# A change to a kernel

A Trainium2 kernel in Tile for eight cores. Each change is traced through the code before it is run; then its result is given, and at the end why.

## The inputs

From the reference program:

~~~python
kernel_name = 'mk_adaln_d1_jaxref_r8_700f6c'
~~~

The reference program's inputs, by name, type and shape, before any split over the cores:

~~~text
L0_attn_hidden_states: bfloat16 [4, 1024, 128]
L0_attn_Wqkv: bfloat16 [384, 128]
L0_attn_bqkv: bfloat16 [384]
L0_attn_Wd: bfloat16 [128, 128]
L0_attn_bd: bfloat16 [128]
L0_ffn_Wq: bfloat16 [512, 128]
L0_ffn_keys: bfloat16 [4, 128, 2, 64]
L0_ffn_down_embed: bfloat16 [2048, 128]
L0_ffn_up_embed: bfloat16 [2048, 128]
L0_ffn_Wg: bfloat16 [512, 128]
L0_ffn_Wu: bfloat16 [512, 128]
L0_ffn_Wd: bfloat16 [128, 512]
L0_c: bfloat16 [4, 128]
L0_wmod: bfloat16 [128, 768]
~~~

## The kernel

This version passes the check below. Parts that the changes do not touch are left out, as marked.

~~~python
import math
import numpy as np
import ml_dtypes
import concourse.bass as bass
import concourse.tile as tile
from concourse import mybir
from concourse.kernels.custom_comms.mesh import tile_mesh_allgather_device, tile_mesh_alltoall_device
BF = mybir.dt.bfloat16
F32 = mybir.dt.float32
U32 = mybir.dt.uint32
Alu = mybir.AluOpType
Act = mybir.ActivationFunctionType
AX = mybir.AxisListType
GRP = [list(range(8))]
# ... lines 15 to 17 left out
def _consts():
# ... lines 19 to 21 left out
    def put(name, arr):
        nonlocal pos
        a = np.zeros((128, arr.shape[1]), np.float32)
        a[: arr.shape[0]] = arr
        cols[name] = (pos, arr.shape[1])
        parts.append(a)
        pos += arr.shape[1]
    put("ident", np.eye(128))
    loc = np.arange(128) % 32
    put("maskL", (np.arange(32)[None] < loc[:, None]).astype(np.float32))
    put("bones", np.repeat(np.eye(4), 32, 0))
    put("eye32", (np.arange(32)[None] == loc[:, None]).astype(np.float32))
    put("iota", np.tile(np.arange(128, dtype=np.float32)[None], (128, 1)))
    put("oneB", np.stack([(np.arange(128) // 32 == b) for b in range(4)]).astype(np.float32))
    c14 = np.zeros((128, 4))
    c14[14::32, 2:4] = 1.0
    put("c14", c14)
    nq = np.zeros((128, 32))
    nk = np.zeros((128, 32))
    for hh in range(4):
        for f in (0, 1, 2, 3, 4, 5, 6, 7, 12, 13):
            nq[32 * hh + f, hh] = 1
        for f in (0, 1, 2, 3, 4, 5, 6, 7, 8, 9):
            nk[32 * hh + f, hh] = 1
    put("nq", nq)
    put("nk", nk)
    put("cmask", np.where(np.arange(128)[None] > np.arange(128)[:, None], -1e30, 0.0))
    t = np.arange(1024, dtype=np.float32)
    C, S = np.cos(t), np.sin(t)
    Tq = np.zeros((128, 1024))
    Tk = np.zeros((128, 1024))
    sc = 8.0 ** -0.5
    for hh in range(4):
        o = 32 * hh
        Tq[o : o + 2] = C
        Tq[o + 2 : o + 8] = 1
        Tq[o + 8 : o + 10] = C
# ... lines 59 to 62 left out
        Tk[o : o + 2] = C
# ... lines 64 to 66 left out
        Tk[o + 10 : o + 12] = C
# ... lines 68 to 72 left out
    cb = np.concatenate(parts, 1)
    qf = list(range(8)) + [0, 1, 1, 0, 1, 0]
    kf = list(range(8)) + [1, 0, 0, 1, 1, 0]
    arr = np.zeros((2, 128, 576), np.float32)
    for half in range(2):
        for g in range(2):
            for hh in range(4):
                head = half * 8 + hh * 2 + g
                for f in range(14):
                    arr[half, head * 8 + qf[f], g * 128 + hh * 32 + f] = 1
                    arr[half, head * 8 + kf[f], 256 + g * 128 + hh * 32 + f] = 1
# ... lines 84 to 87 left out
def kernel(tc, ins, outs):
# ... lines 89 to 98 left out
    def mm(o, l, r, start=True, stop=True, **k):
        return nc.tensor.matmul(o, l, r, start=start, stop=stop, skip_group_check=True, **k)
    sp_cm = tc.sbuf_pool(name="main", bufs=1)
# ... lines 102 to 112 left out
    rla = tc.sbuf_pool(name="rolla", bufs=2)
    ra = rla.__enter__()
    rl = tc.sbuf_pool(name="roll", bufs=2)
    rp = rl.__enter__()
    x_sb = rp.tile([128, 8, 128], BF, name="x_sb", tag="SW")
    xn = rp.tile([128, 8, 128], BF, name="xn", tag="SW")
    down_n = rp.tile([128, 16, 128], BF, name="down_n", tag="Q", bufs=1)
    stg = rp.tile([128, 32, 128], BF, name="stg", tag="Y", bufs=1)
    wq_n, keys_n, wg_n, wu_n, wdf_n = (stg[:, 4 * k : 4 * k + 4, :] for k in range(5))
    up_n = sp.tile([128, 16, 128], BF, name="up_n")
    def C(name, rows=128, a=0, n=None):
        p, w = CC[name]
        return cb[0:rows, p + a : p + a + (w if n is None else n)]
# ... lines 126 to 147 left out
    nc.sync.dma_start(out=wdf_n, in_=ins["L0_ffn_Wd"].rearrange("d (n k) -> d n k", k=128))
    ident = C("ident")
    iota = C("iota")
    hT = sp.tile([128, 1024], BF, name="hT")
    QF = [sp.tile([128, 1024], BF, name=f"QF{g}") for g in range(2)]
    KF = [sp.tile([128, 1024], BF, name=f"KF{g}") for g in range(2)]
    AV = [sp.tile([128, 64], BF, name=f"AV{i}") for i in range(8)]
    Ep = sp.tile([128, 4, 8, 2, 32], BF, name="Ep")
    dInit = sp.tile([128, 8, 72], BF, name="dInit")
    ones = sp.tile([128, 1], BF, name="ones")
    nc.vector.memset(ones[:], 1.0)
    ones1 = sp.tile([1, 128], BF, name="ones1")
    nc.vector.memset(ones1[:], 1.0)
    nhalf = sp.tile([128, 8], F32, name="nhalf")
    nc.gpsimd.memset(nhalf[:], -0.5)
    send = [sp.tile([64, 8, 32], BF, name=f"send{t}") for t in range(4)]
    recv = [sp.tile([64, 8, 32], BF, name=f"recv{t}") for t in range(4)]
    modv = sp.tile([128, 2], F32, name="modv")
    MOD = sp.tile([128, 512], F32, name="MOD")
    wdT = sp.tile([64, 2, 128], BF, name="wdT")
    BIAS = sp.tile([128, 128], F32, name="BIAS")
    fl3 = lambda t: t.rearrange("p a b -> p (a b)")
    def silu_small(dst, src, shape, tagn):
        th = sp.tile(shape, F32, name="th" + tagn)
        nc.scalar.activation(th[:], src, Act.Tanh, scale=0.5)
        nc.vector.tensor_scalar(th[:], th[:], 1.0, 0.5, Alu.add, Alu.mult)
# ... lines 174 to 180 stand in the diff
        return pp.tile(list(shape), dt, name=nm, tag="TF")
    def TU(nm="TU", shape=(128, 8, 32), dt=F32):
        return pp.tile(list(shape), dt, name=nm, tag="TU")
    def RAt(nm="RA", shape=(128, 128), dt=F32):
        return pp.tile(list(shape), dt, name=nm, tag="RA")
    def Wt(nm="w", shape=(128, 512), dt=F32):
        tag = "w"
        if not state["att"]:
            state["n"] += 1
            tag = ("w", "TF", "TU", "RA")[state["n"] % 4]
        return pp.tile(list(shape), dt, name=nm, tag=tag)
    scown = sp.tile([128, 1], BF, name="scown")
    st = sp.tile([128, 8, 6], F32, name="st")
    mv = sp.tile([128, 8, 2], F32, name="mv")
    rstd = sp.tile([128, 8], F32, name="rstd")
    WA = sp.tile([128, 576], BF, name="WA")
    BA = sp.tile([128, 4], F32, name="BA")
    prod = sp.tile([128, 2, 512], BF, name="prod")
# ... lines 199 to 204 stand in the diff
            nc.vector.bn_stats(st[:, n, :], x_sb[:, n, :])
        for n in ns:
            nc.vector.bn_aggr(mv[:, n, :], st[:, n, :])
        r = slice(c * 4, c * 4 + 4)
        nc.vector.tensor_scalar(rstd[:, r], mv[:, r, 1], 1e-5, None, Alu.add)
        gate["pool"] = nc.gpsimd.tensor_tensor(rstd[:, r], rstd[:, r], nhalf[:, r], Alu.pow)
    stats(0)
    silu_small(scown[:], cown[:], [128, 1], "a")
    mps = TU("mps", (128, 2))
    mm(mps[:, 0:1], wmod[:, 0:128], scown[:])
    mm(mps[:, 1:2], wmod[:, 128:256], scown[:], start=False)
    nc.vector.tensor_copy(modv[:, 0:1], mps[:, 0:1])
    nc.vector.tensor_scalar(modv[:, 1:2], mps[:, 1:2], 1.0, None, Alu.add)
    wps = Wt("wps")
    mm(wps[:, 0:256], wqkv[:, 0, :], arr[:, 0:256])
    mm(wps[:, 256:512], wqkv[:, 1, :], arr[:, 256:512], start=False)
    nc.scalar.copy(WA[:, 0:512], wps[:])
    wps2 = Wt("wps2")
    mm(wps2[:, 0:64], wqkv[:, 2, :], arr[:, 512:576])
    nc.scalar.copy(WA[:, 512:576], wps2[:, 0:64])
    bps = RAt("bps")
    for o in range(4):
        mm(bps[:, o : o + 1], arr[:, o * 128 : o * 128 + 128], bqkv[:, o // 2 : o // 2 + 1], start=(o == 0))
    nc.vector.tensor_tensor(BA[:], bps[:, 0:4], C("c14"), Alu.add)
    stats(1)
    def lnorm(c):
        tp = (TF, TU)[c]("tp", (128, 512), BF)
        for n in range(c * 4, c * 4 + 4):
            gate["dve"] = nc.vector.tensor_scalar(xn[:, n, :], x_sb[:, n, :], mv[:, n, 0:1], rstd[:, n : n + 1], Alu.subtract, Alu.mult)
            gate["pe"] = nc.tensor.transpose(tp[:, (n % 4) * 128 : (n % 4) * 128 + 128], xn[:, n, :], ident)
# ... lines 235 to 260 stand in the diff
            nc.vector.tensor_tensor(prod[:, g, :], QF[g][:, cs], KF[g][:, cs], Alu.mult)
            for i in range(4):
                k = i * 128
# ... lines 264 to 269 stand in the diff
            dE[:, r, :].unsqueeze(3).to_broadcast([128, 4, 8, 8]),
            Alu.mult,
        )
# ... lines 273 to 289 stand in the diff
        mm(row[0:1, :], nmb[:], ident)
        rs = sp.tile([1, 128], F32, name="nrs")
        nc.vector.tensor_copy(rs[:], row[0:1, :])
        pr = sp.tile([1, 64], F32, name="npr")
        nc.vector.tensor_tensor(pr[:], rs[:, 0:64], rs[:, 64:128], Alu.mult)
        pm1 = sp.tile([1, 1], F32, name="npm")
        nc.vector.reduce_max(pm1[:], pr[:], axis=AX.X)
        fl = sp.tile([1, 1], mybir.dt.int32, name="nfl")
        nc.vector.tensor_scalar(fl[:], pm1[:], 1000000.0, None, Alu.min)
        rv = nc.values_load(fl[0:1, 0:1], engines=[mybir.EngineType.PE, mybir.EngineType.DVE], min_val=0, max_val=1000000)
        with tc.If(rv > 5625):
            mt = [rp.tile([128, 128], BF, name=f"mt{g}", tag="SW") for g in range(2)]
            for g in range(2):
                nc.vector.memset(mt[g][:], 0.0)
            t2 = rp.tile([128, 128], F32, name="gt", tag="XB", bufs=1)
            m2 = sp.tile([128, 2], F32, name="m2")
            for i in range(8):
                qs = slice(i * 128, i * 128 + 128)
                for g in range(2):
                    for hh in range(4):
                        r = slice(32 * hh, 32 * hh + NF)
                        s_ = S4("sg")
                        sv = s_[:, 0:2, :].rearrange("p a b -> p (a b)")
                        n = (i + 1) * 128
                        for a in range(0, n, 512):
                            w = min(512, n - a)
                            mm(sv[:, a : a + w], QF[g][r, qs], KF[g][r, a : a + w])
                        nc.vector.tensor_tensor(t2[:], sv[:, n - 128 : n], C("cmask"), Alu.add)
                        nc.vector.reduce_max(m2[:, 0:1], t2[:], axis=AX.X)
                        if i:
                            nc.vector.reduce_max(m2[:, 1:2], sv[:, 0 : n - 128], axis=AX.X)
                            nc.vector.tensor_tensor(m2[:, 0:1], m2[:, 0:1], m2[:, 1:2], Alu.max)
                        nc.vector.tensor_scalar(mt[g][:, 32 * hh + 14 : 32 * hh + 15], m2[:, 0:1], -1.0, None, Alu.mult)
                    mp = RAt("mp")
                    mm(mp[:], mt[g][:], ident)
                    nc.vector.tensor_tensor(QF[g][:, qs], QF[g][:, qs], mp[:], Alu.add)
    def packed(c):
        ep = S4("ep")
        for i in range(4):
            for g in range(2):
                for hh in range(4):
                    r = slice(32 * hh, 32 * hh + NF)
                    for s in range(4):
# ... lines 333 to 338 stand in the diff
            )
            epv = Ep[:, hp * 2 : hp * 2 + 2, c * 4 : c * 4 + 4]
            nc.gpsimd.tensor_scalar(epv, epv, 1e38, None, Alu.min)
        yield 1
    ETs, TPs, done = {}, {}, set()
    def scores(i):
        ETs[i] = ET = ra.tile([128, i + 1, 8, 128], BF, name=f"ET{i}", tag=f"ET{i % 4}", bufs=1)
        qs = slice(i * 128, i * 128 + 128)
        for j0 in range(0, i + 1, 4):
            nj = min(4, i + 1 - j0)
            for g in range(2):
                s4 = S4("s_")
                for jj in range(nj):
                    for hh in range(4):
# ... lines 353 to 363 stand in the diff
            yield 1
        ET = ETs[i]
        PT = (TF, TU)[i % 2]
        EpL = ra.tile([128, 4, 2, 32], BF, name="EpL")
        nc.gpsimd.tensor_tensor(
            EpL[:], Ep[:, :, i, :, :], C("maskL").unsqueeze(1).to_broadcast([128, 8, 32]).rearrange("p (a b) d -> p a b d", a=4), Alu.mult
        )
        dZ = ra.tile([128, 8], F32, name="dZ")
        nc.vector.reduce_sum(dZ[:], EpL[:].rearrange("p a b d -> p (a b) d"), axis=AX.X)
        nc.gpsimd.tensor_tensor(dInit[:, i, 64:72], dZ[:], dE[:, i, :], Alu.add)
        Z = PT("Z", (128, 8))
        mm(Z[:], ident, dInit[:, i, 64:72])
        for j in range(i):
            for h in range(8):
                mm(Z[:, h : h + 1], ET[:, j, h, :], ones[:, 0:1], start=False)
# ... lines 379 to 419 stand in the diff
                mm(RA[:, h * 8 : h * 8 + 8], ET[:, j, h, :], AV[j][:, h * 8 : h * 8 + 8], start=False)
        for s in range(4):
            r = slice(32 * s, 32 * s + 32)
            if s:
                for h in range(8):
                    mm(RA[r, h * 8 : h * 8 + 8], ET[0 : 32 * s, i, h, 32 * s : 32 * s + 32], AV[i][0 : 32 * s, h * 8 : h * 8 + 8], start=False)
            R = ra.tile([128, 64], BF, name="R")
            nc.vector.tensor_tensor(
                R[r, :].rearrange("p (h c) -> p h c", c=8),
                RA[r, 0:64].rearrange("p (h c) -> p h c", c=8),
                Zi[r, :].unsqueeze(2).to_broadcast([32, 8, 8]),
                Alu.mult,
            )
            yield 1
            for h in range(8):
# ... lines 435 to 443 stand in the diff
        for _ in g:
            pass
    keysT = sp.tile([128, 4, 128], BF, name="keysT")
    downT = sp.tile([128, 16, 128], BF, name="downT")
    wgT = sp.tile([128, 4, 128], BF, name="wgT")
    wuT = sp.tile([128, 4, 128], BF, name="wuT")
    wdfT = sp.tile([128, 4, 128], BF, name="wdfT")
    wdfull = sp.tile([128, 128], BF, name="wdfull")
    Wc = sp.tile([128, 1024], BF, name="Wc")
    bvb = sp.tile([128, 128], BF, name="bvb")
# ... lines 454 to 459 stand in the diff
        scr = sp.tile([4, 128], F32, name="scr")
        nc.vector.tensor_copy(sc3[:, 0, :], sc4[:])
        nc.vector.tensor_tensor(scr[:], sc4[:], sc3[:, 0, :], Alu.subtract)
        nc.vector.tensor_copy(sc3[:, 1, :], scr[:])
        nc.vector.tensor_tensor(scr[:], scr[:], sc3[:, 1, :], Alu.subtract)
        nc.vector.tensor_copy(sc3[:, 2, :], scr[:])
        tq = Wt("tq", (128, 3, 4), BF)
        for n in range(3):
            nc.tensor.transpose(tq[:, n, :], sc3[:, n, :], ident[0:4, 0:4])
# ... lines 469 to 474 stand in the diff
            for n in range(3):
# ... lines 476 to 481 stand in the diff
        for src, dst in ((256, 0), (640, 384)):
            nc.scalar.activation(mabs[:], mods[:, src : src + 128], Act.Abs)
            nc.gpsimd.tensor_scalar(sgn[:], mods[:, src : src + 128], 0.0, 2.0, Alu.is_ge, Alu.mult)
            nc.gpsimd.tensor_scalar(sgn[:], sgn[:], -1.0, None, Alu.add)
            nc.gpsimd.tensor_scalar(mabs[:], mabs[:], 0.25, None, Alu.max)
            nc.gpsimd.tensor_tensor(mexp[:, dst : dst + 128], sgn[:], mabs[:], Alu.mult)
# ... lines 488 to 499 stand in the diff
                nc.tensor.transpose(t1[:, n * 128 : n * 128 + 128], sr, ident)
            nc.scalar.copy(dst, t1[:, 0 : len(srcs) * 128])
# ... lines 502 to 515 stand in the diff
        nc.tensor.transpose(t1[0:64, 256:384], wd_n[:, 64:128], ident)
# ... lines 517 to 522 stand in the diff
                r = slice(64 * p, 64 * p + 64)
# ... lines 524 to 529 stand in the diff
        mm(bp[:, 0:128], ones1[:], bd[:], start=False)
# ... lines 531 to 550 stand in the diff
        nc.vector.bn_stats(st2[:], xo[:])
# ... lines 552 to 680 stand in the diff
                G.rearrange("p (q a x) -> p q a x", a=4, x=16),
# ... lines 682 to 695 stand in the diff
        tile_mesh_allgather_device(tc, every[:], ob[:], "R p f -> S p R f", replica_groups=GRP)
        for b in range(4):
            nc.sync.dma_start(out=out[b, 256 * t : 256 * t + 256, :].rearrange("(r u) d -> u r d", u=32), in_=every[32 * b : 32 * b + 32, :, :])
        yield 1
    class Lane:
        def __init__(self, gens):
            self.q, self.w = list(gens), 0
        def step(self):
            if self.w > 1:
                self.w -= 1
                return
            while self.q:
                try:
                    self.w = next(self.q[0])
                    return
                except StopIteration:
                    self.q.pop(0)
        def finish(self):
            while self.q:
                self.w = 0
                self.step()
    def early():
        yield from packed(1)
        yield from scores(1)
        yield from scores(2)
# ... lines 721 to 738 stand in the diff
            tl[1].step()
            sl[0].step()
            sl[1].step()
        for i in range(8):
            if i + 3 < 8:
                sl[0].q.append(scores(i + 3))
                tl[(i + 3) % 2].q.append(tphase(i + 3))
            for _ in chain(i):
                tl[0].step()
                tl[1].step()
                sl[0].step()
                sl[1].step()
                for l in back:
                    l.step()
            while i + 1 < 8 and i + 1 not in TPs:
                tl[0].step()
                tl[1].step()
                sl[0].step()
                sl[1].step()
            if i in (1, 3, 5):
                if i == 1:
                    sl[1].finish()
                lane = Lane([ffn(i // 2)])
                lane.w = 4
                back.append(lane)
    state["att"] = False
    for l in back:
        l.finish()
    run(ffn(3))
    for cm in (pcm, rl, rla, sp_cm):
        cm.__exit__(None, None, None)
~~~

## The check

Each version is built for the chip and then run in the instruction-level simulator with its race detector on. The run must end, and the outputs must be finite and agree with the reference within bounds. A version can fail by a data race, a semaphore race, a deadlock, NaN or inf, wrong values, a read of memory that it has not written, or a refusal by the build. The simulator fills memory that was never written with NaN and refuses most reads of bytes that still belong to an earlier tile. Tile gives a tile its slot at its first write; tiles of one tag take their slots in the order in which the code first writes them, while other ready work may be reordered; a deadlock over slots is found when the kernel is built.

## Change 1, to the kernel above

~~~diff
--- before.py
+++ after.py
@@ -174,7 +174,7 @@
         nc.vector.tensor_tensor(dst, th[:], src, Alu.mult)
     pcm = tc.psum_pool(name="ps", bufs=1)
     pp = pcm.__enter__()
-    state = {"att": True, "n": 0}
+    state = {"att": True, "n": 0, "busy": False}
     def S4(nm="S"):
         return pp.tile([128, 4, 512], F32, name=nm, tag="S")
     def TF(nm="TF", shape=(128, 8, 64), dt=F32):
@@ -199,6 +199,7 @@
     dE = sp.tile([128, 8, 8], F32, name="dE")
     Vs = sp.tile([128, 64, 8], F32, name="Vs")
     gate = {}
+    sqs = []
     def stats(c):
         ns = range(c * 4, c * 4 + 4)
         for n in ns:
@@ -235,26 +236,40 @@
         gate["act"] = nc.scalar.activation(hT[:, c * 512 : c * 512 + 512], tp[:], Act.Identity, bias=modv[:, 0:1], scale=modv[:, 1:2])
     def feats(c):
         cs = slice(c * 512, c * 512 + 512)
-        fps = S4("fp")
+        fps = S4("fp") if c == 0 else None
+        alt = (TF, TU, RAt, Wt)
+        sq4 = rp.tile([128, 4, 512], BF, name="sq4", tag=("XB", "SW")[c], bufs=1 + c)
         for g in range(2):
             for a, (F, T) in enumerate(((QF, "Tq"), (KF, "Tk"))):
                 o = a * 2 + g
-                if o != 0:
-                    yield 1
-                fp = fps[:, o, :]
+                fp = fps[:, o, :] if c == 0 else alt[o]("fp", (128, 512))[:]
                 mm(fp, WA[:, o * 128 : o * 128 + 128], hT[:, cs])
                 if a == 0:
                     nc.vector.scalar_tensor_tensor(F[g][:, cs], fp, BA[:, o : o + 1], C(T)[:, cs], Alu.add, Alu.mult)
                 else:
-                    fa = rp.tile([128, 512], BF, name="fa")
+                    fa = rp.tile([128, 512], BF, name="fa", bufs=3)
                     nc.scalar.activation(fa[:], fp, Act.Identity, bias=BA[:, o : o + 1])
                     nc.vector.tensor_tensor(F[g][:, cs], fa[:], C(T)[:, cs], Alu.mult)
+                k = a * 2 + g
+                sq = sq4[:, k, :]
+                if a == 0:
+                    nc.scalar.activation(sq, F[g][:, cs], Act.Square)
+                else:
+                    nc.vector.tensor_tensor(sq, F[g][:, cs], F[g][:, cs], Alu.mult)
+                sqs.append((k, c, sq))
     def diagv(c):
+        while state["busy"]:
+            yield 1
+        state["busy"] = True
         vp = Wt("vp", (128, 4, 64))
         for n in range(4):
             mm(vp[:, n, :], hT[:, (c * 4 + n) * 128 : (c * 4 + n) * 128 + 128], WA[:, 512:576], start=(n == 0))
         nc.scalar.copy(fl3(Vs[:, c * 32 : c * 32 + 32, :]), fl3(vp[:]))
-        yield 1
+        state["busy"] = False
+        yield 1
+        while state["busy"]:
+            yield 1
+        state["busy"] = True
         dg = Wt("dg", (128, 32))
         for g in range(2):
             cs = slice(c * 512, c * 512 + 512)
@@ -264,6 +279,7 @@
                 mm(dg[:, i * 8 + g : i * 8 + 8 : 2], prod[:, g, k : k + 128], C("bones"), start=(g == 0 and i == 0))
         r = slice(c * 4, c * 4 + 4)
         nc.scalar.activation(fl3(dE[:, r, :]), dg[:], Act.Exp)
+        state["busy"] = False
         nc.vector.tensor_tensor(
             dInit[:, r, 0:64].rearrange("p i (h c) -> p i h c", c=8),
             Vs[:, c * 32 : c * 32 + 32, :].rearrange("p (i h) c -> p i h c", i=4),
@@ -273,17 +289,11 @@
         yield 1
     def guard():
         nm = sp.tile([128, 2], F32, name="nm")
-        nps = [TF("np0", (128, 512)), TU("np1", (128, 512))]
-        for k, src in enumerate((QF[0], QF[1], KF[0], KF[1])):
-            sq = rp.tile([128, 1024], BF, name="sq", tag="SW")
-            if k % 2:
-                nc.scalar.activation(sq[:], src[:], Act.Square)
-            else:
-                nc.vector.tensor_tensor(sq[:], src[:], src[:], Alu.mult)
-            for c in range(2):
-                mm(nps[c][32 * k : 32 * k + 32, :], C("nq" if k < 2 else "nk"), sq[:, c * 512 : c * 512 + 512])
+        np_ = S4("np")
+        for k, c, sq in sqs:
+            mm(np_[32 * k : 32 * k + 32, c, :], C("nq" if k < 2 else "nk"), sq)
         for c in range(2):
-            nc.vector.tensor_reduce(nm[:, c : c + 1], nps[c][:], axis=AX.X, op=Alu.max)
+            nc.vector.tensor_reduce(nm[:, c : c + 1], np_[:, c, :], axis=AX.X, op=Alu.max)
         nmb = sp.tile([128, 1], BF, name="nmb")
         nc.vector.tensor_tensor(nmb[:], nm[:, 0:1], nm[:, 1:2], Alu.max)
         row = RAt("nrow")
@@ -333,6 +343,7 @@
                         sl = slice((c * 4 + i) * 128 + 32 * s, (c * 4 + i) * 128 + 32 * s + 32)
                         o = (i * 2 + g) * 32
                         mm(ep[32 * s : 32 * s + 32, hh, o : o + 32], QF[g][r, sl], KF[g][r, sl], start=(i == 0 and g == 0))
+        yield 1
         for hp in range(2):
             nc.scalar.activation(
                 Ep[:, hp * 2 : hp * 2 + 2, c * 4 : c * 4 + 4].rearrange("p h b c d -> p h (b c d)"), ep[:, hp * 2 : hp * 2 + 2, 0:256], Act.Exp
@@ -353,11 +364,14 @@
                         r = slice(32 * hh, 32 * hh + NF)
                         js = slice((j0 + jj) * 128, (j0 + jj) * 128 + 128)
                         mm(s4[:, hh, jj * 128 : jj * 128 + 128], KF[g][r, js], QF[g][r, qs], start=(jj == 0))
+                yield 1
                 for hh in range(4):
                     nc.scalar.activation(
                         ET[:, j0 : j0 + nj, hh * 2 + g, :], s4[:, hh, 0 : nj * 128].rearrange("p (j q) -> p j q", q=128), Act.Exp
                     )
-                yield 1 if nj < 3 else 3
+                    if hh == 1 and nj > 2:
+                        yield 1
+                yield 1
         done.add(i)
     def tphase(i):
         while i not in done:
@@ -379,41 +393,57 @@
         for s in range(1, 4):
             for h in range(8):
                 mm(Z[32 * s : 32 * s + 32, h : h + 1], ET[0 : 32 * s, i, h, 32 * s : 32 * s + 32], ones[0 : 32 * s, 0:1], start=False)
-        yield 2
+        yield 1
         Zi = ra.tile([128, 8], F32, name="Zi", bufs=4)
         nc.vector.reciprocal(Zi[:], Z[:])
         F = ra.tile([128, 8, 32], BF, name="F0")
         FT = ra.tile([128, 8, 32], BF, name="FT0")
         nc.gpsimd.tensor_tensor(F[:], EpL[:].rearrange("p a b d -> p (a b) d"), Zi[:].unsqueeze(2).to_broadcast([128, 8, 32]), Alu.mult)
+        yield 1
         nc.vector.transpose(fl3(FT[:]), fl3(F[:]))
         FTT = ra.tile([128, 8, 64], BF, name="FTT1")
         nc.gpsimd.tensor_tensor(FTT[:, :, 32:64], FT[:], C("eye32").unsqueeze(1).to_broadcast([128, 8, 32]), Alu.add)
+        yield 2
         NT, cur = FT, F
         for k in range(1, 6):
-            lo, hi = (0 if k < 5 else 32), (32 if k == 1 else 64)
             pa = PT("pa", (128, 8, 64))
             for h in range(8):
                 for s in range(4):
                     r = slice(32 * s, 32 * s + 32)
-                    rhs = NT[r, h, :] if k == 1 else FTT[r, h, lo:hi]
-                    mm(pa[r, h, lo:hi], cur[r, h, :], rhs, start=(h == 0))
+                    if k == 1:
+                        mm(pa[r, h, 0:32], cur[r, h, :], NT[r, h, :], start=(h == 0))
+                        mm(pa[r, h, 32:64], NT[r, h, :], cur[r, h, :], start=False)
+                    elif k < 4:
+                        mm(pa[r, h, :], cur[r, h, :], FTT[r, h, :], start=(h == 0))
+                    else:
+                        mm(pa[r, h, 32:64], cur[r, h, :], FTT[r, h, 32:64], start=(h == 0))
+                        if k == 4:
+                            mm(pa[r, h, 0:32], FTT[r, h, 0:32], cur[r, h, :], start=False)
+            yield 1
             if k == 5:
                 TT = ra.tile([128, 8, 32], BF, name="T5", bufs=4)
                 nc.vector.tensor_tensor(TT[:], pa[:, :, 32:64], FTT[:, :, 32:64], Alu.add)
                 break
             new = ra.tile([128, 8, 64], BF, name=f"FTT{k + 1}") if k > 1 else FTT
             nxt = ra.tile([128, 8, 32], BF, name=f"F{k}")
-            nc.scalar.copy(new[:, :, 0:32], pa[:, :, 0:32])
-            nc.vector.transpose(nxt[:], new[:, :, 0:32])
-            if k > 1:
+            if k == 4:
+                nc.scalar.copy(nxt[:], pa[:, :, 0:32])
+            else:
+                nc.scalar.copy(new[:, :, 0:32], pa[:, :, 0:32])
+            if k == 1:
+                nc.scalar.copy(nxt[:], pa[:, :, 32:64])
+            else:
                 nc.vector.tensor_tensor(new[:, :, 32:64], pa[:, :, 32:64], FTT[:, :, 32:64], Alu.add)
+            yield 1
+            if k in (2, 3):
+                nc.vector.transpose(nxt[:], new[:, :, 0:32])
+                yield 1
             FTT, cur = new, nxt
-            yield 2
         TPs[i] = TT, Zi
         yield 1
     def chain(i):
         ET, (TT, Zi) = ETs[i], TPs[i]
-        RA = RAt("RA", (128, 128))
+        RA = RAt("RA", (128, 256))
         mm(RA[:, 0:64], ident, dInit[:, i, 0:64])
         for j in range(i):
             for h in range(8):
@@ -435,9 +465,8 @@
                 mm(RA[r, 64 + h * 8 : 72 + h * 8], TT[r, h, :], R[r, h * 8 : h * 8 + 8], start=(h == 0))
             nc.vector.tensor_copy(AV[i][r, :], RA[r, 64:128])
             yield 1
-        at = Wt("at")
-        mm(at[0:64, 0:128], AV[i][:], ident)
-        nc.vector.tensor_copy(fl3(send[i // 2][:, (i % 2) * 4 : (i % 2) * 4 + 4, :]), at[0:64, 0:128])
+        mm(RA[0:64, 128:256], AV[i][:], ident)
+        nc.vector.tensor_copy(fl3(send[i // 2][:, (i % 2) * 4 : (i % 2) * 4 + 4, :]), RA[0:64, 128:256])
         if i % 2 == 1:
             tile_mesh_alltoall_device(tc, recv[i // 2][:], send[i // 2][:], replica_groups=GRP)
     def run(g):
@@ -454,6 +483,8 @@
     xb = sp.tile([128, 4, 128], F32, name="xb")
     gaT, sbT, cbT, gbT = (MOD[:, k * 128 : k * 128 + 128] for k in range(4))
     def prep():
+        while state["busy"]:
+            yield 1
         sc4 = sp.tile([4, 128], F32, name="sc4")
         silu_small(sc4[:], call[:], [4, 128], "b")
         sc3 = sp.tile([4, 3, 128], BF, name="sc3")
@@ -469,6 +500,8 @@
         scT = sp.tile([128, 3, 4], BF, name="scT")
         nc.vector.tensor_copy(scT[:], tq[:])
         yield 1
+        while state["busy"]:
+            yield 1
         mods = sp.tile([4, 768], F32, name="mods")
         for c, (lo, hi) in enumerate(((0, 512), (512, 768))):
             m4 = Wt("m4")
@@ -476,6 +509,8 @@
                 mm(m4[0:4, 0 : hi - lo], scT[:, n, :], wmod[:, lo:hi], start=(n == 0), stop=(n == 2))
             nc.scalar.copy(mods[:, lo:hi], m4[0:4, 0 : hi - lo])
             yield 1
+            while state["busy"]:
+                yield 1
         mexp = sp.tile([4, 512], F32, name="mexp")
         mabs = sp.tile([4, 128], F32, name="mabs")
         sgn = sp.tile([4, 128], F32, name="sgn")
@@ -488,12 +523,16 @@
         nc.gpsimd.tensor_copy(mexp[:, 128:256], mods[:, 384:512])
         nc.gpsimd.tensor_scalar(mexp[:, 256:384], mods[:, 512:640], 1.0, None, Alu.add)
         yield 3
+        while state["busy"]:
+            yield 1
         oneB = sp.tile([4, 128], F32, name="oneB")
         nc.gpsimd.tensor_copy(oneB[:], C("oneB", 4))
         me = Wt("me")
         mm(me[:], oneB[:], mexp[:])
         nc.scalar.copy(MOD[:], me[:])
         yield 1
+        while state["busy"]:
+            yield 1
         def tgrp(dst, srcs):
             t1 = Wt("t1", (128, 1024), BF)
             for n, sr in enumerate(srcs):
@@ -502,14 +541,24 @@
         for a in range(4):
             tgrp(fl3(downT[:, a * 4 : a * 4 + 4, :]), [down_n[:, a * 4 + n, :] for n in range(4)])
             yield 1
+            while state["busy"]:
+                yield 1
         tgrp(fl3(keysT[:]), [keys_n[:, n, :] for n in range(4)])
         yield 1
+        while state["busy"]:
+            yield 1
         tgrp(fl3(wgT[:]), [wg_n[:, n, :] for n in range(4)])
         yield 1
+        while state["busy"]:
+            yield 1
         tgrp(fl3(wuT[:]), [wu_n[:, n, :] for n in range(4)])
         yield 1
+        while state["busy"]:
+            yield 1
         tgrp(fl3(wdfT[:]), [wdf_n[:, n, :] for n in range(4)])
         yield 1
+        while state["busy"]:
+            yield 1
         t1 = Wt("t1", (128, 1024), BF)
         nc.tensor.transpose(t1[:, 0:128], wd_n[:], ident)
         nc.tensor.transpose(t1[0:64, 128:256], wd_n[:, 0:64], ident)
@@ -517,6 +566,8 @@
         nc.scalar.copy(wdfull[:], t1[:, 0:128])
         nc.scalar.copy(fl3(wdT[:]), t1[0:64, 128:384])
         yield 1
+        while state["busy"]:
+            yield 1
         for p in range(2):
             wcp = Wt("wcp")
             for h in range(4):
@@ -524,6 +575,8 @@
                 mm(wcp[:, h * 128 : h * 128 + 128], wq_n[r, h, :], keysT[r, h, :], start=(h == 0))
             nc.scalar.copy(Wc[:, p * 512 : p * 512 + 512], wcp[:])
             yield 1
+            while state["busy"]:
+                yield 1
         nc.gpsimd.tensor_copy(bvb[:], bqkv[:, 2:3].to_broadcast([128, 128]))
         bp = Wt("bp")
         mm(bp[:, 0:128], bvb[:], wdfull[:], stop=False)
@@ -531,20 +584,28 @@
         nc.vector.tensor_tensor(BIAS[:], bp[:, 0:128], gaT, Alu.mult)
         nc.gpsimd.tensor_tensor(xb[:], xres[:], BIAS[:].unsqueeze(1).to_broadcast([128, 4, 128]), Alu.add)
         yield 1
+        while state["busy"]:
+            yield 1
     with tc.issue_after(gate["pool"].ins):
         iotaY = sp.tile([128, 128, 32], BF, name="iotaY")
         nc.gpsimd.tensor_copy(iotaY[:], iota.unsqueeze(2).to_broadcast([128, 128, 32]))
     def ffn(t):
         W = Wt
-        tanh = t < 2
-        xo = rp.tile([128, 128], F32, name="xo")
+        tanh = t < 3
+        xo = rp.tile([128, 128], F32, name="xo", bufs=3)
         rc = rp.tile([64, 2, 128], BF, name="rc")
         nc.gpsimd.tensor_copy(rc[:].rearrange("p h (b u) -> p h b u", u=32), recv[t][:].rearrange("p (b h) u -> p h b u", h=2))
+        while state["busy"] and state["att"]:
+            yield 1
+        state["busy"] = True
         ap_ = W("ap_")
         for hf in range(2):
             mm(ap_[:, 0:128], rc[:, hf, :], wdT[:, hf, :], start=(hf == 0), stop=(hf == 1))
+        yield 1
         nc.vector.tensor_tensor(xo[:], ap_[:, 0:128], gaT, Alu.mult)
+        state["busy"] = False
         nc.vector.tensor_tensor(xo[:], xo[:], xb[:, t, :], Alu.add)
+        yield 1
         st2 = rp.tile([128, 6], F32, name="st2")
         mv2 = rp.tile([128, 2], F32, name="mv2")
         rs2 = rp.tile([128, 1], F32, name="rs2")
@@ -552,129 +613,209 @@
         nc.vector.bn_aggr(mv2[:], st2[:])
         nc.vector.tensor_scalar(rs2[:], mv2[:, 1:2], 1e-5, None, Alu.add)
         nc.gpsimd.tensor_tensor(rs2[:], rs2[:], nhalf[:, 0:1], Alu.pow)
+        yield 3
         hn = rp.tile([128, 128], F32, name="hn")
         nc.vector.tensor_scalar(hn[:], xo[:], mv2[:, 0:1], rs2[:], Alu.subtract, Alu.mult)
         nc.vector.tensor_tensor(hn[:], hn[:], cbT, Alu.mult)
+        yield 1
         hb = rp.tile([128, 128], BF, name="hb")
         nc.vector.tensor_tensor(hb[:], hn[:], sbT, Alu.add)
-        yield 4
+        yield 1
+        while state["busy"] and state["att"]:
+            yield 1
+        state["busy"] = True
         tps = W("tps", (128, 128), BF)
         nc.tensor.transpose(tps[:], hb[:], ident)
+        yield 1
         h2 = rp.tile([128, 128], BF, name="h2")
         nc.vector.tensor_copy(h2[:], tps[:])
+        state["busy"] = False
         yield 1
         vx = rp.tile([128, 8, 8], F32, name="vx")
         vi = rp.tile([128, 8, 8], U32, name="vi")
+        vf = rp.tile([128, 8, 8], F32, name="vf")
+        cand = rp.tile([128, 4, 8, 8], F32, name="cand", bufs=1)
+        top = rp.tile([128, 4, 8], F32, name="top")
+        pk = rp.tile([128, 4, 8], U32, name="pk")
+        SW = rp.tile([128, 128, 16], BF, name="SW")
+        sgt = rp.tile([128, 512], BF, name="sgt")
+        am = rp.tile([128, 4, 128], BF, name="am")
         for p in range(2):
+            while state["busy"] and state["att"]:
+                yield 1
+            state["busy"] = True
             sim = W("sim")
             mm(sim[:], h2[:], Wc[:, p * 512 : p * 512 + 512])
+            yield 1
+            sims = rp.tile([128, 512], F32, name="sims", bufs=1)
+            nc.scalar.copy(sims[:], sim[:])
+            state["busy"] = False
+            yield 1
             for q in range(4):
-                nc.vector.max(vx[:, p * 4 + q, :], sim[:, q * 128 : q * 128 + 128])
+                nc.vector.max(vx[:, p * 4 + q, :], sims[:, q * 128 : q * 128 + 128])
+                if q == 1:
+                    yield 1
+            yield 1
             for q in range(4):
-                nc.vector.max_index(vi[:, p * 4 + q, :], vx[:, p * 4 + q, :], sim[:, q * 128 : q * 128 + 128])
+                nc.vector.max_index(vi[:, p * 4 + q, :], vx[:, p * 4 + q, :], sims[:, q * 128 : q * 128 + 128])
+                if q == 1:
+                    yield 1
+            yield 1
+        def gate_up():
+            for a in range(4):
+                while state["busy"] and state["att"]:
+                    yield 1
+                state["busy"] = True
+                w_ = W("w_")
+                for n in range(4):
+                    mm(w_[:, n * 128 : n * 128 + 128], downT[:, a * 4 + n, :], h2[:], start=(n == 0))
+                yield 1
+                swv = SW[:, :, a * 4 : a * 4 + 4].rearrange("p t x -> p x t")
+                wv = w_[:].rearrange("p (b t) -> p b t", t=128)
+                if tanh:
+                    th = rp.tile([128, 4, 128], F32, name="th", bufs=1)
+                    th1 = rp.tile([128, 4, 128], BF, name="th1")
+                    wc_ = rp.tile([128, 4, 128], BF, name="wc_")
+                    nc.scalar.activation(fl3(th[:]), w_[:], Act.Tanh, scale=0.5)
+                    nc.scalar.copy(fl3(wc_[:]), w_[:])
+                    state["busy"] = False
+                    nc.gpsimd.tensor_scalar(th1[:], th[:], 1.0, None, Alu.add)
+                    nc.gpsimd.tensor_tensor(swv, th1[:], wc_[:], Alu.mult)
+                else:
+                    nc.scalar.activation(swv, wv, Act.Silu)
+                    state["busy"] = False
+                yield 1
+            while state["busy"] and state["att"]:
+                yield 1
+            state["busy"] = True
+            mg = W("mg")
+            for n in range(4):
+                mm(mg[:, n * 128 : n * 128 + 128], wgT[:, n, :], h2[:], start=(n == 0))
+            yield 1
+            if tanh:
+                th = rp.tile([128, 4, 128], F32, name="th", bufs=1)
+                th1 = rp.tile([128, 4, 128], BF, name="th1")
+                wc_ = rp.tile([128, 4, 128], BF, name="wc_")
+                nc.scalar.activation(fl3(th[:]), mg[:], Act.Tanh, scale=0.5)
+                nc.scalar.copy(fl3(wc_[:]), mg[:])
+                state["busy"] = False
+                nc.gpsimd.tensor_scalar(fl3(th1[:]), fl3(th[:]), 1.0, None, Alu.add)
+                nc.gpsimd.tensor_tensor(sgt[:], fl3(th1[:]), fl3(wc_[:]), Alu.mult)
+            else:
+                nc.scalar.activation(sgt[:], mg[:], Act.Silu)
+                state["busy"] = False
+            yield 1
+            while state["busy"] and state["att"]:
+                yield 1
+            state["busy"] = True
+            mu = W("mu")
+            for n in range(4):
+                mm(mu[:, n * 128 : n * 128 + 128], wuT[:, n, :], h2[:], start=(n == 0))
+            yield 1
+            nc.vector.scalar_tensor_tensor(fl3(am[:]), sgt[:], 0.5 if tanh else 1.0, mu[:], Alu.mult, Alu.mult)
+            state["busy"] = False
+            yield 1
+        def topk():
+            nc.gpsimd.tensor_copy(vf[:], vi[:])
+            nc.vector.tensor_tensor(
+                cand[:], vx[:, 0:4, :].unsqueeze(3).to_broadcast([128, 4, 8, 8]), vx[:, 4:8, :].unsqueeze(2).to_broadcast([128, 4, 8, 8]), Alu.add
+            )
+            yield 1
+            for h in range(4):
+                nc.vector.max(top[:, h, :], cand[:, h].rearrange("p a b -> p (a b)"))
+            yield 1
+            for h in range(4):
+                nc.vector.max_index(pk[:, h, :], top[:, h, :], cand[:, h].rearrange("p a b -> p (a b)"))
+            yield 1
+            ij = rp.tile([128, 2, 32], U32, name="ij")
+            pkf = pk[:].rearrange("p a b -> p (a b)")
+            nc.vector.tensor_scalar(ij[:, 0], pkf, 3, None, Alu.logical_shift_right)
+            nc.vector.tensor_scalar(ij[:, 1], pkf, 7, None, Alu.bitwise_and)
+            ijf = rp.tile([128, 2, 32], BF, name="ijf")
+            nc.gpsimd.tensor_copy(ijf[:], ij[:])
+            pe = rp.tile([128, 4, 8], F32, name="pe")
+            nc.vector.tensor_tensor(pe[:], top[:], top[:, :, 0:1].to_broadcast([128, 4, 8]), Alu.subtract)
+            nc.scalar.activation(pe[:], pe[:], Act.Exp)
+            yield 1
+            oh = rp.tile([128, 64, 8], F32, name="oh", bufs=1)
+            nc.vector.tensor_tensor(
+                oh[:], fl3(ijf[:]).unsqueeze(2).to_broadcast([128, 64, 8]), iota[:, 0:8].unsqueeze(1).to_broadcast([128, 64, 8]), Alu.is_equal
+            )
+            nc.gpsimd.tensor_tensor(
+                oh[:].rearrange("p (a k) i -> p a k i", a=8),
+                oh[:].rearrange("p (a k) i -> p a k i", a=8),
+                vf[:].unsqueeze(2).to_broadcast([128, 8, 8, 8]),
+                Alu.mult,
+            )
+            yield 1
+            ps = rp.tile([128, 4], F32, name="psm")
+            nc.vector.reduce_sum(ps[:], pe[:], axis=AX.X)
+            nc.vector.reciprocal(ps[:], ps[:])
+            if tanh:
+                nc.vector.tensor_scalar(ps[:], ps[:], 0.5, None, Alu.mult)
+            VV = rp.tile([128, 3, 4, 8], BF, name="VV")
+            nc.vector.tensor_tensor(VV[:, 2], pe[:], ps[:].unsqueeze(2).to_broadcast([128, 4, 8]), Alu.mult)
             yield 2
-        vf = rp.tile([128, 8, 8], F32, name="vf")
-        nc.gpsimd.tensor_copy(vf[:], vi[:])
-        cand = rp.tile([128, 4, 8, 8], F32, name="cand")
-        nc.vector.tensor_tensor(
-            cand[:], vx[:, 0:4, :].unsqueeze(3).to_broadcast([128, 4, 8, 8]), vx[:, 4:8, :].unsqueeze(2).to_broadcast([128, 4, 8, 8]), Alu.add
-        )
-        top = rp.tile([128, 4, 8], F32, name="top")
-        pk = rp.tile([128, 4, 8], U32, name="pk")
-        for h in range(4):
-            nc.vector.max(top[:, h, :], cand[:, h].rearrange("p a b -> p (a b)"))
-        for h in range(4):
-            nc.vector.max_index(pk[:, h, :], top[:, h, :], cand[:, h].rearrange("p a b -> p (a b)"))
-        ij = rp.tile([128, 2, 32], U32, name="ij")
-        pkf = pk[:].rearrange("p a b -> p (a b)")
-        nc.vector.tensor_scalar(ij[:, 0], pkf, 3, None, Alu.logical_shift_right)
-        nc.vector.tensor_scalar(ij[:, 1], pkf, 7, None, Alu.bitwise_and)
-        ijf = rp.tile([128, 2, 32], F32, name="ijf")
-        nc.gpsimd.tensor_copy(ijf[:], ij[:])
-        oh = rp.tile([128, 64, 8], F32, name="oh")
-        nc.vector.tensor_tensor(
-            oh[:], fl3(ijf[:]).unsqueeze(2).to_broadcast([128, 64, 8]), iota[:, 0:8].unsqueeze(1).to_broadcast([128, 64, 8]), Alu.is_equal
-        )
-        nc.gpsimd.tensor_tensor(
-            oh[:].rearrange("p (a k) i -> p a k i", a=8),
-            oh[:].rearrange("p (a k) i -> p a k i", a=8),
-            vf[:].unsqueeze(2).to_broadcast([128, 8, 8, 8]),
-            Alu.mult,
-        )
-        pe = rp.tile([128, 4, 8], F32, name="pe")
-        nc.vector.tensor_tensor(pe[:], top[:], top[:, :, 0:1].to_broadcast([128, 4, 8]), Alu.subtract)
-        nc.scalar.activation(pe[:], pe[:], Act.Exp)
-        ps = rp.tile([128, 4], F32, name="psm")
-        nc.vector.reduce_sum(ps[:], pe[:], axis=AX.X)
-        nc.vector.reciprocal(ps[:], ps[:])
-        if tanh:
-            nc.vector.tensor_scalar(ps[:], ps[:], 0.5, None, Alu.mult)
-        VV = rp.tile([128, 3, 4, 8], BF, name="VV")
-        nc.vector.tensor_tensor(VV[:, 2], pe[:], ps[:].unsqueeze(2).to_broadcast([128, 4, 8]), Alu.mult)
-        ixy = rp.tile([128, 2, 32], F32, name="ixy")
-        nc.vector.reduce_sum(fl3(ixy[:]), oh[:], axis=AX.X)
-        big = rp.tile([128, 32], F32, name="big")
-        nc.vector.tensor_scalar(big[:], ixy[:, 0], 16.0, 127.0, Alu.is_ge, Alu.mult)
-        vfl = VV[:].rearrange("p a b c -> p a (b c)")
-        nc.vector.tensor_tensor(vfl[:, 1], big[:], ixy[:, 1], Alu.max)
-        nc.vector.tensor_scalar(vfl[:, 0], ixy[:, 0], 15.0, None, Alu.min)
-        SW = rp.tile([128, 128, 16], BF, name="SW")
-        for a in range(4):
-            w_ = W("w_")
-            for n in range(4):
-                mm(w_[:, n * 128 : n * 128 + 128], downT[:, a * 4 + n, :], h2[:], start=(n == 0))
-            swv = SW[:, :, a * 4 : a * 4 + 4].rearrange("p t x -> p x t")
-            wv = w_[:].rearrange("p (b t) -> p b t", t=128)
-            if tanh:
-                th = rp.tile([128, 4, 128], BF, name="th")
-                nc.scalar.activation(fl3(th[:]), w_[:], Act.Tanh, scale=0.5)
-                nc.vector.scalar_tensor_tensor(swv, th[:], 1.0, wv, Alu.add, Alu.mult)
-            else:
-                nc.scalar.activation(swv, wv, Act.Silu)
-            yield 1
-        mg = W("mg")
-        for n in range(4):
-            mm(mg[:, n * 128 : n * 128 + 128], wgT[:, n, :], h2[:], start=(n == 0))
-        sgt = rp.tile([128, 512], F32, name="sgt", bufs=1)
-        if tanh:
-            nc.scalar.activation(sgt[:], mg[:], Act.Tanh, scale=0.5)
-            nc.vector.scalar_tensor_tensor(sgt[:], sgt[:], 1.0, mg[:], Alu.add, Alu.mult)
-        else:
-            nc.scalar.activation(sgt[:], mg[:], Act.Silu)
-        yield 1
-        mu = W("mu")
-        for n in range(4):
-            mm(mu[:, n * 128 : n * 128 + 128], wuT[:, n, :], h2[:], start=(n == 0))
-        am = rp.tile([128, 4, 128], BF, name="am")
-        nc.vector.scalar_tensor_tensor(fl3(am[:]), sgt[:], 0.5 if tanh else 1.0, mu[:], Alu.mult, Alu.mult)
-        yield 1
+            ixy = rp.tile([128, 2, 32], F32, name="ixy")
+            nc.vector.reduce_sum(fl3(ixy[:]), oh[:], axis=AX.X)
+            yield 1
+            big = rp.tile([128, 32], F32, name="big")
+            nc.vector.tensor_scalar(big[:], ixy[:, 0], 16.0, 127.0, Alu.is_ge, Alu.mult)
+            vfl = VV[:].rearrange("p a b c -> p a (b c)")
+            nc.vector.tensor_tensor(vfl[:, 1], big[:], ixy[:, 1], Alu.max)
+            nc.vector.tensor_scalar(vfl[:, 0], ixy[:, 0], 15.0, None, Alu.min)
+            yield 1
+            res.append(vfl)
+        res = []
+        gu, tk = gate_up(), topk()
+        live = [tk, gu]
+        while live:
+            for g in list(live):
+                try:
+                    next(g)
+                except StopIteration:
+                    live.remove(g)
+            yield 1
+        vfl = res[0]
+        while state["busy"] and state["att"]:
+            yield 1
+        state["busy"] = True
         vt = W("vt")
         for t4 in range(4):
             for v in range(3):
                 mm(vt[32 * t4 : 32 * t4 + 32, v * 32 : v * 32 + 32], vfl[:, v], ident[:, 32 * t4 : 32 * t4 + 32], start=(v == 0))
+        yield 1
         vts = rp.tile([128, 3, 32], BF, name="vts")
         nc.vector.tensor_copy(fl3(vts[:]), vt[:, 0:96])
+        state["busy"] = False
+        pm = rp.tile([128, 4, 32], BF, name="pm")
+        nc.vector.tensor_tensor(pm[:], vts[:, 2].unsqueeze(1).to_broadcast([128, 4, 32]), C("bones").unsqueeze(2).to_broadcast([128, 4, 32]), Alu.mult)
+        yield 1
         X = rp.tile([128, 16, 32], BF, name="X", bufs=1)
         nc.vector.tensor_tensor(X[:], iotaY[:, 0:16, :], vts[:, 0].unsqueeze(1).to_broadcast([128, 16, 32]), Alu.is_equal)
-        pm = rp.tile([128, 4, 32], BF, name="pm")
-        nc.vector.tensor_tensor(pm[:], vts[:, 2].unsqueeze(1).to_broadcast([128, 4, 32]), C("bones").unsqueeze(2).to_broadcast([128, 4, 32]), Alu.mult)
+        yield 1
         XB = rp.tile([128, 4, 16, 32], BF, name="XB", bufs=1)
-        nc.vector.tensor_tensor(XB[:], X[:].unsqueeze(1).to_broadcast([128, 4, 16, 32]), pm[:].unsqueeze(2).to_broadcast([128, 4, 16, 32]), Alu.mult)
+        for a in range(2):
+            al = slice(2 * a, 2 * a + 2)
+            nc.vector.tensor_tensor(
+                XB[:, al], X[:].unsqueeze(1).to_broadcast([128, 2, 16, 32]), pm[:, al].unsqueeze(2).to_broadcast([128, 2, 16, 32]), Alu.mult
+            )
+            yield 1
         Y = rp.tile([128, 128, 32], BF, name="Y", bufs=1)
         for c in range(4):
             cs = slice(c * 32, c * 32 + 32)
             nc.vector.tensor_tensor(Y[:, cs, :], iotaY[:, cs, :], vts[:, 1].unsqueeze(1).to_broadcast([128, 32, 32]), Alu.is_equal)
-        yield 4
+            yield 1
         Q = rp.tile([128, 16, 128], BF, name="Q", bufs=1)
         for u in range(4):
-            if state["att"]:
-                G = W("G")[:]
-            else:
-                if u == 0:
-                    g4 = S4("G4")
-                G = g4[:, u, :]
+            while state["busy"] and state["att"]:
+                yield 1
+            state["busy"] = True
+            G = W("G")[:]
             for q in range(8):
                 mm(G[:, q * 64 : q * 64 + 64], Y[:, :, u * 8 + q], XB[:, :, :, u * 8 + q].rearrange("p a b -> p (a b)"), start=(q == 0))
+            if state["att"]:
+                yield 1
             ql = slice(u * 8, u * 8 + 8)
             nc.vector.tensor_tensor(
                 Q[:].rearrange("p x (a q) -> p q a x", a=4)[:, ql],
@@ -682,14 +823,20 @@
                 SW[:].rearrange("p (a q) x -> p q a x", a=4)[:, ql],
                 Alu.mult,
             )
-            yield 1
+            state["busy"] = False
+            yield 1
+        while state["busy"] and state["att"]:
+            yield 1
+        state["busy"] = True
         o_ = W("o_")
         for n in range(4):
             mm(o_[:, 0:128], am[:, n, :], wdfT[:, n, :], start=(n == 0), stop=False)
         for n in range(16):
             mm(o_[:, 0:128], Q[:, n, :], up_n[:, n, :], start=False, stop=(n == 15))
+        yield 1
         fo = rp.tile([128, 128], F32, name="fo")
         nc.vector.tensor_tensor(fo[:], o_[:, 0:128], gbT, Alu.mult)
+        state["busy"] = False
         ob = rp.tile([128, 128], BF, name="ob")
         nc.vector.tensor_tensor(ob[:], fo[:], xo[:], Alu.add)
         every = rp.tile([128, 8, 128], BF, name="every")
@@ -721,18 +868,16 @@
         yield from diagv(1)
     lnorm(0)
     lnorm(1)
-    run(feats(0))
-    run(feats(1))
-    pl = Lane([prep()])
-    for _ in range(60):
-        pl.step()
+    feats(0)
+    feats(1)
     guard()
-    with tc.manual_schedule(engines={mybir.EngineType.PE}):
+    ENG = mybir.EngineType
+    with tc.manual_schedule(engines={ENG.PE, ENG.DVE, ENG.Activation}):
         run(packed(0))
         run(scores(0))
         run(diagv(0))
         tl = [Lane([tphase(0), tphase(2)]), Lane([tphase(1)])]
-        sl = [Lane([early()]), pl]
+        sl = [Lane([early()]), Lane([prep()])]
         back = []
         while 0 not in TPs:
             tl[0].step()
~~~

### Trace

1. Hunks in diff order.
 - `state` gains `"busy"`; `sqs` is a Python list.
 - `feats` loses its yields. For c=1 it uses PSUM tags TF, TU, RA, w instead of S. It adds `sq4` (SBUF tags XB, SW), `fa` goes to 3 buffers, and the squares move here.
 - `diagv` takes and drops `busy` around `vp` and `dg`.
 - `guard` uses one S tile `np_` and the saved squares.
 - `packed` and `scores` yield while holding S.
 - `tphase` has a new power recurrence and more yields.
 - `chain` puts the final transpose in RA[0:64,128:256] instead of a w tile.
 - `prep` gets waits on `busy`.
 - `ffn` gets `busy`, `sims`, `th1`, `wc_`, the interleaved `gate_up`/`topk`, and G tiles from W.
 - The driver calls `feats` directly, drops the 60 prep steps, and holds DVE and Activation to manual order as well as PE.

2. `feats`: does the direct call run the body? No `yield` is left in it, so `feats(0)` is an ordinary call. `alt[o]` with (128,512) F32 fills 2048 B, one bank. S is 4 banks and TF, TU, RA, w one each: 8 in all. `k = a*2+g` gives 0,1 for QF and 2,3 for KF, matching `"nq" if k < 2`.

3. `sq4` slots. XB is 4*512*2 = 4096 B, the size of the later `XB`. SW holds `x_sb` and `xn` first; `sq4` of c=1 is third and needs `x_sb`, whose last reads are in `lnorm(1)`, earlier in the code. `gt` and `mt` follow guard's matmuls, which are the last reads of `sq4`. These orders close.

4. `guard`: are all of `np_[:, c, :]` written? k=0..3 at `32 * k : 32 * k + 32` cover four quadrants for banks c=0 and 1. Each matmul has start=True in its own bank × quadrant, so no clear hits another sum.

5. Recurrence. With cur=F and NT=Fᵀ, k=1 gives columns 0:32 FᵀFᵀ=(F²)ᵀ and 32:64 `NT`ᵀ`cur`=F². The latter is copied to `nxt`, formerly got by a DVE transpose. k=2,3 compute both halves and transpose. At k=4, columns 0:32 are FTT[0:32]ᵀ·cur = F⁸F⁸ = F¹⁶, copied straight to `nxt`; `new[:, :, 0:32]` stays unwritten. Is it read? k=5 uses only `FTT[r, h, 32:64]`, and `TT` adds `FTT[:, :, 32:64]`. Not read.

6. Accumulate bits there. The h=0 matmul clears its bank × quadrant, and the second has `start=False` into disjoint columns with clear bits, so it overwrites. The Trainium skill's PSUM page states exactly this idiom. For h>0 the columns are also new.

7. `chain`: the matmul into RA[0:64,128:256] defaults to start=True and clears quadrants 0 and 1. Does a sum still need those bits? All four s trips have ended and RA columns 0:128 have been read, so nothing accumulates afterwards. 256 F32 is 1 KiB, within the bank.

8. Manual order on PE, DVE and ACT can turn a tile reuse written before the older tile's last read into a deadlock. Under manual order, tag S is used only by `packed` and `scores`, both run first or in `sl[0]`: one generator at a time. TF and TU belong to the even and odd `tphase` lanes. RA belongs to `chain`. Tag w is shared by `diagv`, `prep` and the `ffn` lanes.

9. Tag w. `diagv` drops `busy` before each yield, with no yield between. `prep` never sets it; each prep tile (`tq`, `m4`, `me`, `t1`, `wcp`, `bp`) is evacuated before its yield. Could `sl[1].finish()` spin for ever? Only an ffn holds `busy` across a yield, and the first is appended after that finish. It cannot.

10. `ffn` releases. ap_, tps, sim, each w_, mg, mu, vt, each G and o_ all reach `state["busy"] = False` before the next acquire. `topk` takes no W tile. No self-wait.

11. Lane overlap. `chain` yields 8 times, so back lanes step 16 times between starts, of which 3 go to `lane.w = 4`. Let s number ffn(0)'s effective steps. s1 ap_, s6 hn, s9 h2, s10 sim, s13 max done. ffn(1) starts at s17, ffn(2) at s33, and manual order ends at s45.

12. Contention by hand. ffn(0) ends with sims at s21, starts w_ at s22, and alternates with ffn(1): tps of ffn(1) at s25, h2 at s26, sim at s28, sims written s29. sims has one buffer and ffn(0) finished at s21: fine. ffn(0) reaches mg at s32 and, after a wait on ffn(2)'s ap_, mu at s35, released s36. ffn(1) writes its second sims at s37 and ends with it at s41. ffn(2) writes h2 at s41; h2 has two buffers, and ffn(0)'s last read was mu at s35. ffn(2) writes sims at s44, after s41. cand of ffn(1) at s42 follows ffn(0)'s reads near s24. `xo` needs three live copies and has `bufs=3`.

13. After the region, ffn(1) is suspended holding a w tile, and ffn(0)'s finish rotates TF, TU, RA, w for its four G tiles. Does G u=3 wait for a read written later? Yes, for ffn(1)'s tanh and copy. Those need only `th` and `wc_`, whose earlier users are complete; outside manual order, ready work may pass the waiting write. It closes by that rule, though it is the thinnest place.

14. tphase slots: tphase(i+3) is queued when i's chain begins, and i+1 shares its lane, so at most two are live in two-buffer tags. `T5` and `Zi` have 4 for i..i+3. ET{i%4} is reused by scores(i+3) only after chain(i-1).

15. Operands. The GpSimd instructions read `th`, `th1`, `wc_` in SBUF, none in PSUM. `swv` is [128,4,128], as is `th1`. `ijf` in bf16 holds 0..7 exactly. bf16 in `sgt`, `th1` and `wc_` rounds at the level of the other bf16 tiles. The 0.5 factors follow `tanh`, now t<3, in both `ps` and `am`.

16. SBUF growth: fa +1024, xo +512, sims +2048, th1 and wc_ +4096, cand −1024, oh −2048, ijf −256; th and sgt unchanged: about 4.3 KiB. The full sum cannot be formed, since several allocations are left out; it looks well filled, which leaves some build risk.

17. Prior reads: `prep` ends before ffn(0), so MOD, xb and the transposed weights are written first, and down_n and stg are read before Q and Y reuse their slots.

18. No fault was found. The riskiest new access is the w tile held over yields, closed by the `busy` tests and, at the exit, by free reordering. The forecast is a pass, with slot deadlock or space as the remaining doubt.

Verdict before the run: it passes the check (chance of passing: 77 in 100).

### Result

The version passed the check.

## Why change 1 passed

A near version deadlocked:

~~~text
concourse.bass_interp.DeadlockException: Deadlock detected!
Tile xo_4925 (needed by I-4942, InstTensorTensor from kernel.py::605) is waiting for a slot of tag 'xo' (without tag= or offset=, a tile's tag is its name) of pool 'roll' (bufs=2); all of that tag's slots are held by xo_2918, xo_3810.
Tile mu_4986 (needed by I-4987, InstMatmult from kernel.py::100) is waiting for a slot of tag 'w' of pool 'ps' (bufs=1); all of that tag's slots are held by ap__4928.
If the tiles on a line above must be live at the same time, raise bufs= for their tag or give some of them another tag.
[cut]
~~~

From that version to this one:

~~~diff
--- before.py
+++ after.py
@@ -593,5 +593,5 @@
         W = Wt
         tanh = t < 3
-        xo = rp.tile([128, 128], F32, name="xo")
+        xo = rp.tile([128, 128], F32, name="xo", bufs=3)
         rc = rp.tile([64, 2, 128], BF, name="rc")
         nc.gpsimd.tensor_copy(rc[:].rearrange("p h (b u) -> p h b u", u=32), recv[t][:].rearrange("p (b h) u -> p h b u", h=2))
~~~

The place most likely to break is the residual tile `xo`. Each `ffn` writes it near its start and reads it last in `nc.vector.tensor_tensor(ob[:], fo[:], xo[:], Alu.add)`. `chain` yields eight times, so a new `ffn` starts every 16 back-lane steps. Counted by hand, `ffn(2)` writes its `xo` at step 34, while `ffn(0)` is still before `mu` and `ffn(1)` is live. Three copies are live, and `bufs=3` holds them.

With two buffers, the near version stops at build. xo_4925 finds both slots held by xo_2918 and xo_3810, by the count those of `ffn(0)` and `ffn(1)`. The waiting write also reads `ap_`, so ap__4928 keeps the one `w` slot and mu_4986 waits. The `ob` read that would free a slot depends on `mu` through `am` and `o_`, so the two waits hold each other. The DVE order that `manual_schedule` now fixes puts `am` behind the waiting write as well. This agrees with the count, where `ffn(0)`'s `mu` comes right after `ffn(2)`'s `ap_`.

The rule comes from the message and the code: tiles live together need a slot each where the read that frees a slot must follow the write that waits for it.

The earlier kernel also had two `xo` slots. Its `ffn` took 24 effective steps, so `ffn(0)` ended before `ffn(2)` began at 33, and only PE was held.

On a chip. No chip run of this version is shown, and a pass in the simulator leaves that open.

The trace in hindsight. The forecast was right. Steps 11 and 12 decided it: the starts at s1, s17 and s33, `mu` at s35 after a wait on `ap_`, and "`xo` needs three live copies and has `bufs=3`" all recount, and the near version's message names the same pair of waits. Step 18 ranked the held `w` tile as riskiest, though the run shows `xo` as the line that breaks when narrowed. Step 16's growth recounts to 4352 bytes, but its total rested on left-out lines; the pass settles that the space suffices. Step 13 leaned on reordering outside the manual region; the pass settles that no slot deadlock arises there. Step 14 writes one tag loosely: `scores(i+3)` reuses `ET{(i+3)%4}`, the tag that `chain(i-1)` has finished with, so its conclusion stands.

To carry over. When a change slows interleaved generators or puts more engines under manual order, step them by hand, count how many copies of each long-lived tile are live at once, and compare that with its `bufs`.
